# A change to a kernel

A Trainium2 kernel in raw Bass. Each change is traced through the code before it is run; then its result is given, and at the end why.

## The inputs

From the reference program:

~~~python
kernel_name = 'mk_cond_resid_d2_seqx_r2_655991'
_drawn_inputs = setup_inputs
def setup_inputs(seed: int=0):
    np.random.seed(seed)
    _w = jnp.asarray
    def _rec_inputs():
        import jax
        import jax.numpy as jnp
        _rk = jax.random.key(seed)
        x = -0.0003929 + 0.9999 * jax.random.normal(jax.random.fold_in(_rk, 1), (64, 128, 512), jnp.float32)
        _lenS = 128 - jax.random.randint(jax.random.fold_in(_rk, 7), (64,), 0, max(1, 128 // 4) + 1, jnp.int32)
        _lenS2 = 128 - jax.random.randint(jax.random.fold_in(_rk, 8), (64,), 0, max(1, 128 // 4) + 1, jnp.int32)
        itok_B_0_2 = jax.random.randint(jax.random.fold_in(_rk, 11), (64,), 0, 3, jnp.int32)
        itok_B_0_63 = jax.random.randint(jax.random.fold_in(_rk, 12), (64,), 0, 64, jnp.int32)
        return (x, itok_B_0_2, itok_B_0_63)
    x, itok_B_0_2, itok_B_0_63 = _rec_inputs()
    def _L0_cond_setup():
        import jax, jax.numpy as jnp
        import numpy as np
        NEG_INF = -1e+30
        key = jax.random.key(seed)
        k1, k2, k3, k4, k5 = jax.random.split(key, 5)
        B, S, D, A = (16, 512, 512, 128)
        hidden = jax.random.normal(k1, (B, S, D), dtype=jnp.float32)
        W1 = jax.random.normal(k2, (D, A), dtype=jnp.float32) / np.sqrt(D)
        b1 = jax.random.normal(k3, (A,), dtype=jnp.float32) * 0.01
        v = jax.random.normal(k4, (A,), dtype=jnp.float32) / np.sqrt(A)
        prompt_type_ids = jax.random.randint(k5, (B,), 0, 3, dtype=jnp.int32)
        return {'hidden': hidden, 'W1': W1, 'b1': b1, 'v': v, 'prompt_type_ids': prompt_type_ids}
    _L0_cond_all = _L0_cond_setup()
    _L0_cond_in = {k: v for k, v in _L0_cond_all.items() if k in ('W1', 'b1', 'v')}
    del _L0_cond_all
    def _L1_cond_setup():
        import jax, jax.numpy as jnp
        import numpy as np
        NUM_CATEGORIES = 64
        INPUT_DIM = 512
        HIDDEN_DIM = 512
        B = 128
        S = 64
        key = jax.random.key(seed)
        kx, kc, kw = jax.random.split(key, 3)
        x = jax.random.normal(kx, (B, S, INPUT_DIM), dtype=jnp.float32)
        cat_ids = jax.random.randint(kc, (B,), 0, NUM_CATEGORIES, dtype=jnp.int32)
        W = 0.02 * jax.random.normal(kw, (NUM_CATEGORIES, INPUT_DIM, HIDDEN_DIM), dtype=jnp.float32)
        b = jnp.zeros((NUM_CATEGORIES, HIDDEN_DIM), dtype=jnp.float32)
        return {'x': x, 'cat_ids': cat_ids, 'W': W, 'b': b}
    _L1_cond_all = _L1_cond_setup()
    _L1_cond_in = {k: v for k, v in _L1_cond_all.items() if k in ('W', 'b')}
    del _L1_cond_all
    return {'x': x, 'itok_B_0_2': itok_B_0_2, 'itok_B_0_63': itok_B_0_63, 'L0_cond_W1': _L0_cond_in['W1'], 'L0_cond_b1': _L0_cond_in['b1'], 'L0_cond_v': _L0_cond_in['v'], 'L1_cond_W': _L1_cond_in['W'], 'L1_cond_b': _L1_cond_in['b']}
def setup_inputs(seed=0):
    import zlib
    import numpy as np
    out = dict(_drawn_inputs(seed))
    spreads = {'L1_cond_b': (0.0, 0.1)}
    factors = {'L0_cond_W1': 4.115, 'L0_cond_b1': 8.0, 'L0_cond_v': 3.449}
    for name, (base, spread) in spreads.items():
        noise = np.random.default_rng([zlib.crc32(name.encode()), seed]).standard_normal(out[name].shape)
        drawn = base * np.exp(spread * noise) if base else spread * noise
        out[name] = jnp.asarray(drawn.astype(out[name].dtype))
    for name, factor in factors.items():
        out[name] = (out[name] * factor).astype(out[name].dtype)
    return out
~~~

## The kernel

This version passes the check below.

~~~python
from contextlib import ExitStack
import concourse.bass as bass
from concourse import mybir
ALU = mybir.AluOpType
ACT = mybir.ActivationFunctionType
AXIS_X = mybir.AxisListType.X
F32 = mybir.dt.float32
F32R = mybir.dt.float32r
BF16 = mybir.dt.bfloat16
I32 = mybir.dt.int32
MASKED = -1e30
def program(nc, xg, ids, w1, w, bias, out):
    GROUPS, P, DC, GS = xg.shape
    A = w1.shape[1] // DC
    C = w.shape[0]
    D = w.shape[3]
    S = P
    G = GS // S
    B = GROUPS * G
    assert A == P and w1.shape[1] == DC * A + 2 and D == DC * P and C == P // 2
    HALF = DC // 2
    NX, NT, NW, NH, NL, NZ, NO, NY = 3, 2, 5, 4, 3, 3, 4, 5
    WIDE = (1, 3)
    assert NO == G
    RAW = G
    ctx = ExitStack()
    with ctx:
        def sb(name, shape, dt):
            return ctx.enter_context(nc.sbuf_tensor(name, shape, dt))
        def bank(name):
            return ctx.enter_context(nc.psum_tensor(name, [P, 512], F32))
        def sem(name):
            return ctx.enter_context(nc.semaphore(name))
        x_raw = [sb(f"x_raw{i}", [P, DC, GS], F32) for i in range(NX)]
        xT_hi = [sb(f"xT_hi{i}", [P, DC, GS], F32R) for i in range(NT)]
        xT_lo = [sb(f"xT_lo{i}", [P, DC, GS], F32R) for i in range(NT)]
        w_raw = [sb(f"w_raw{i}", [P, DC, D], F32) for i in range(NW)]
        w_hi = [sb(f"w_hi{i}", [P, DC, D], F32R) for i in range(NH)]
        w_lo = [sb(f"w_lo{i}", [P, DC, D], F32R) for i in range(NL)]
        z_hi = [sb(f"z_hi{i}", [P, D], F32R) for i in range(NZ)]
        z_lo = [sb(f"z_lo{i}", [P, D], F32R) for i in range(NZ)]
        out_sb = [sb(f"out_sb{i}", [P, D], F32) for i in range(NO)]
        attn = sb("attn", [P, GS], F32)
        av_hi = sb("av_hi", [P, GS], F32R)
        av_lo = sb("av_lo", [P, GS], F32R)
        probs = sb("probs", [P, G, S], F32)
        mix_hi = [sb(f"mix_hi{i}", [P, G, S], F32R) for i in range(2)]
        mix_lo = [sb(f"mix_lo{i}", [P, G, S], F32R) for i in range(2)]
        w1_hi = sb("w1_hi", [P, DC, A], F32R)
        w1_lo = sb("w1_lo", [P, DC, A], F32R)
        b_both = sb("b_both", [P, D], F32R)
        b_raw = sb("b_raw", [P, D], F32)
        ident = sb("ident", [P, P], F32)
        ones = sb("ones", [P, P], F32R)
        warm = sb("warm", [P, 256], BF16)
        one_hot = sb("one_hot", [P, B], F32R)
        is_prefix = sb("is_prefix", [P, B], F32)
        is_postfix = sb("is_postfix", [P, B], F32)
        seen = sb("seen", [P, B], F32)
        cat_high = sb("cat_high", [P, B], F32)
        row_prefix = sb("row_prefix", [1, B], F32)
        row_postfix = sb("row_postfix", [1, B], F32)
        type_row = sb("type_row", [1, B], I32)
        ids_row = sb("ids_row", [1, 2 * B], I32)
        ids_all = sb("ids_all", [P, 2 * B], F32)
        cat_all = ids_all[:, 0:B]
        type_all = ids_all[:, B:2 * B]
        mask = [sb(f"mask{i}", [P, G, S], BF16) for i in range(2)]
        penalty = sb("penalty", [P, 3, S], BF16)
        ids_bf = sb("ids_bf", [1, 2 * B], BF16)
        ones_bf = sb("ones_bf", [1, P], BF16)
        w1_pack = sb("w1_pack", [P, DC * A + 2], F32)
        w1_raw = w1_pack[:, 0:DC * A].rearrange("p (c a) -> p c a", c=DC)
        b1_col = w1_pack[:, DC * A:DC * A + 1]
        v_col = w1_pack[:, DC * A + 1:DC * A + 2]
        neg_max = sb("neg_max", [P, G], F32)
        row_sum = sb("row_sum", [P, G], F32)
        row_div = sb("row_div", [P, G], F32)
        row_scale = sb("row_scale", [P, G], F32)
        row_i = sb("row_i", [P, 3], I32)
        row_f = sb("row_f", [P, 3], F32)
        table = sb("table", [P, 1], F32)
        ps_y = [bank(f"ps_y{i}") for i in range(NY)]
        ps_pre = bank("ps_pre")
        ps_scores = bank("ps_scores")
        ps_pT = bank("ps_pT")
        ids_in = sem("ids_in")
        w1_in = sem("w1_in")
        ids_bf_ready = sem("ids_bf_ready")
        ids_spread = sem("ids_spread")
        ids_ready = sem("ids_ready")
        b_low_in = sem("b_low_in")
        b_high_in = sem("b_high_in")
        x0_in = [sem(f"x0_in{h}") for h in range(2)]
        x_in = [sem(f"x_in{i}") for i in range(NX)]
        w_in = [sem(f"w_in{i}") for i in range(NW)]
        out_stored = [sem(f"out_stored{i}") for i in range(NO)]
        pool_step = sem("pool_step")
        consts_ready = sem("consts_ready")
        warm_ready = sem("warm_ready")
        ones_ready = sem("ones_ready")
        setup_step = sem("setup_step")
        kinds_step = sem("kinds_step")
        kinds_ready = sem("kinds_ready")
        row_f_ready = sem("row_f_ready")
        seen_ready = sem("seen_ready")
        w1_hi_ready = sem("w1_hi_ready")
        w1_lo_ready = sem("w1_lo_ready")
        b_hi_ready = sem("b_hi_ready")
        bias_ready = sem("bias_ready")
        wi_ready = sem("wi_ready")
        pool_wi_ready = sem("pool_wi_ready")
        w_hi_ready = sem("w_hi_ready")
        w_lo_ready = sem("w_lo_ready")
        xT_hi_ready = sem("xT_hi_ready")
        xT_lo_ready = sem("xT_lo_ready")
        pre_done = sem("pre_done")
        attn_ready = sem("attn_ready")
        av_hi_ready = sem("av_hi_ready")
        av_lo_ready = sem("av_lo_ready")
        scores_done = sem("scores_done")
        mask_ready = sem("mask_ready")
        neg_max_ready = sem("neg_max_ready")
        exp_ready = sem("exp_ready")
        div_ready = sem("div_ready")
        scale_ready = sem("scale_ready")
        probs_ready = sem("probs_ready")
        probsT_done = sem("probsT_done")
        mix_hi_ready = sem("mix_hi_ready")
        mix_lo_ready = sem("mix_lo_ready")
        xw_done = sem("xw_done")
        z_hi_ready = sem("z_hi_ready")
        z_lo_ready = sem("z_lo_ready")
        pz_done = sem("pz_done")
        out_ready = sem("out_ready")
        sum_ready = sem("sum_ready")
        wide_in = [sem(f"wide_in{i}") for i in range(G)]
        block = ctx.enter_context(nc.Block())
        halves = [slice(h * HALF, (h + 1) * HALF) for h in range(2)]
        def w_count(k):
            return k - RAW + 1
        def wi_count(k):
            return {3: 6, 4: 5}.get(k, k + 2 - pool_count(k - 1))
        def by_pool(k):
            return k > G and (k % G in (1, 2) or k % G == 0 and k > 2 * G)
        def pool_count(k):
            return sum(by_pool(i) for i in range(k + 1))
        def wide(k):
            return k % G in WIDE
        def sum_count(k):
            return sum(wide(i) for i in range(k + 1))
        def wait_out(engine, k):
            if wide(k):
                engine.wait_ge(sum_ready, sum_count(k))
            else:
                engine.wait_ge(out_ready, k + 1 - sum_count(k))
        @block.sync
        def _(sp):
            def load_w(k):
                cat = sp.value_load(ids_row[0:1, k:k + 1], min_val=0, max_val=C - 1)
                if k - NW >= RAW:
                    sp.wait_ge(w_lo_ready, w_count(k - NW))
                elif k >= NW:
                    sp.wait_ge(xw_done, k - NW + 1)
                sp.dma_start(w_raw[k % NW][:], w[bass.ds(cat, 1)].rearrange("a p c h -> p (a c) h"))\
                    .then_inc(w_in[k % NW], 16)
            def load_x(g):
                if g == NX:
                    sp.wait_ge(xw_done, RAW)
                elif g > NX:
                    sp.wait_ge(xT_lo_ready, g - NX)
                    sp.wait_ge(pre_done, g - NX + 1)
                sp.dma_start(x_raw[g % NX][:], xg[g]).then_inc(x_in[g % NX], 16)
            def store(k):
                wait_out(sp, k)
                sp.dma_start(out[k], out_sb[k % NO][:]).then_inc(out_stored[k % NO], 16)
            def load_wide(k):
                cat = sp.value_load(ids_row[0:1, k:k + 1], min_val=0, max_val=C - 1)
                if k >= NO:
                    sp.wait_ge(out_stored[k % NO], 16 * (k // NO))
                sp.dma_start(out_sb[k % NO][:], bias[bass.ds(cat, 1), :].to_broadcast([P, D])).then_inc(wide_in[k % G], 16)
            sp.dma_start(ids_row[:], ids.rearrange("(a n) -> a n", a=1)).then_inc(ids_in, 16)
            for h, c in enumerate(halves):
                sp.dma_start(x_raw[0][:, c, :], xg[0][:, c, :]).then_inc(x0_in[h], 16)
            sp.wait_ge(ids_in, 16)
            sp.wait_ge(x0_in[1], 16)
            load_w(1)
            load_w(2)
            load_x(1)
            load_w(4)
            load_w(3)
            load_w(5)
            sp.dma_start(b_raw[0:C, :], bias).then_inc(b_low_in, 16)
            sp.dma_start(b_raw[C:P, :], bias).then_inc(b_high_in, 16)
            load_x(2)
            load_w(6)
            load_wide(WIDE[0])
            load_wide(WIDE[1])
            for t in range(B + 3):
                g, b = t // G, t % G
                if t >= 3:
                    store(t - 3)
                if b == 3 and g + 3 < GROUPS:
                    load_x(g + 3)
                if b == 2 and 1 <= g < GROUPS:
                    load_wide(G * g + WIDE[0])
                if b == 0 and 2 <= g <= GROUPS:
                    load_wide(G * (g - 1) + WIDE[1])
                if t + 2 + NW < B:
                    load_w(t + 2 + NW)
            for slot in range(NO):
                sp.wait_ge(out_stored[slot], 16 * (B // NO + (1 if slot < B % NO else 0)))
        @block.gpsimd
        def _(pool):
            def add_identity(k):
                pool.wait_ge(w_in[k % NW], 16 * (k // NW + 1))
                if k % G == 1 and k - 2 > G:
                    pool.wait_ge(w_lo_ready, w_count(k - 2))
                elif k % G == 2 and k - 2 > G:
                    pool.wait_ge(av_lo_ready, k // G + 1)
                elif k % G == 0:
                    pool.wait_ge(w_lo_ready, w_count(k - 2))
                blocks = w_raw[k % NW][:].rearrange("p c (i j) -> p (c i) j", j=P)[:, ::DC + 1, :]
                eye = ident[:].rearrange("p (a j) -> p a j", a=1).to_broadcast([P, DC, P])
                nc.gpsimd.tensor_tensor(blocks, blocks, eye, ALU.add).then_inc(pool_wi_ready, 1)
            def mask_group(g):
                if g >= 2:
                    pool.wait_ge(neg_max_ready, g - 1)
                for i in range(G):
                    kind = pool.value_load(type_row[0:1, G * g + i:G * g + i + 1], min_val=0, max_val=2)
                    last = nc.gpsimd.tensor_copy(mask[g % 2][:, i:i + 1, :], penalty[:, bass.ds(kind, 1), :])
                last.then_inc(mask_ready, 1)
            nc.gpsimd.memset(ident[:], 0.0).then_inc(pool_step, 1)
            nc.gpsimd.memset(penalty[:], 0.0).then_inc(pool_step, 1)
            pool.wait_ge(pool_step, 2)
            nc.gpsimd.affine_select(out=ident[:], in_=ident[:], compare_op=ALU.not_equal, fill=1.0, base=0,
                                    pattern=[[-1, P]], channel_multiplier=1).then_inc(consts_ready, 1)
            nc.gpsimd.affine_select(out=penalty[:, 0, :], in_=penalty[:, 0, :], compare_op=ALU.is_ge,
                                    fill=MASKED, base=0, pattern=[[-1, S]], channel_multiplier=1)\
                .then_inc(consts_ready, 1)
            nc.gpsimd.affine_select(out=penalty[:, 1, :], in_=penalty[:, 1, :], compare_op=ALU.is_ge,
                                    fill=MASKED, base=0, pattern=[[1, S]], channel_multiplier=-1)\
                .then_inc(consts_ready, 1)
            nc.gpsimd.affine_select(out=penalty[:, 2, :], in_=penalty[:, 2, :], compare_op=ALU.not_equal,
                                    fill=MASKED, base=0, pattern=[[-1, S]], channel_multiplier=1)\
                .then_inc(consts_ready, 1)
            nc.gpsimd.iota(row_i[:, 0:1], pattern=[[0, 1]], base=2 - S, channel_multiplier=1)\
                .then_inc(consts_ready, 1)
            nc.gpsimd.iota(row_i[:, 1:2], pattern=[[0, 1]], base=1, channel_multiplier=-1)\
                .then_inc(consts_ready, 1)
            nc.gpsimd.iota(row_i[:, 2:3], pattern=[[0, 1]], base=0, channel_multiplier=1)\
                .then_inc(consts_ready, 1)
            pool.wait_ge(consts_ready, 7)
            pool.wait_ge(kinds_ready, 1)
            mask_group(0)
            mask_group(1)
            pool.wait_ge(seen_ready, 1)
            for g in range(GROUPS):
                if g >= 3:
                    add_identity(G * g)
                if g >= 1:
                    add_identity(G * g + 1)
                    add_identity(G * g + 2)
                pool.wait_ge(exp_ready, g + 1)
                if g >= 1:
                    pool.wait_ge(scale_ready, g)
                nc.gpsimd.tensor_tensor(row_div[:], row_sum[:], seen[:, G * g:G * (g + 1)], ALU.mult)\
                    .then_inc(div_ready, 1)
                if g + 2 < GROUPS:
                    mask_group(g + 2)
        @block.scalar
        def _(act):
            def split_xT_hi(g):
                act.wait_ge(x_in[g % NX], 16 * (g // NX + (1 if g % NX else 0)))
                if g > NT:
                    act.wait_ge(xw_done, G * (g - NT + 1))
                nc.scalar.activation(xT_hi[g % NT][:], x_raw[g % NX][:], ACT.Copy).then_inc(xT_hi_ready, 1)
            def split_w_hi(k):
                if by_pool(k):
                    act.wait_ge(pool_wi_ready, pool_count(k))
                else:
                    act.wait_ge(wi_ready, wi_count(k))
                if k - NH >= RAW:
                    act.wait_ge(xw_done, k - NH + 1)
                nc.scalar.activation(w_hi[k % NH][:], w_raw[k % NW][:], ACT.Copy).then_inc(w_hi_ready, 1)
            def tanh_group(g):
                act.wait_ge(pre_done, g + 1)
                if g >= 1:
                    act.wait_ge(scores_done, g)
                nc.scalar.activation(attn[:], ps_pre[:], ACT.Tanh, bias=b1_col).then_inc(attn_ready, 1)
                act.wait_ge(attn_ready, g + 1)
                nc.scalar.activation(av_hi[:], attn[:], ACT.Copy, scale=v_col).then_inc(av_hi_ready, 1)
            def exp_group(g):
                act.wait_ge(neg_max_ready, g + 1)
                if g >= 1:
                    act.wait_ge(probsT_done, g)
                for i in range(G):
                    last = nc.scalar.activation(probs[:, i, :], ps_scores[:, i * S:(i + 1) * S], ACT.Exp,
                                                bias=neg_max[:, i:i + 1], scale=-1.0, accum_out=row_sum[:, i:i + 1])
                last.then_inc(exp_ready, 1)
            def scale_group(g):
                act.wait_ge(scale_ready, g + 1)
                for i in range(G):
                    last = nc.scalar.activation(probs[:, i, :], probs[:, i, :], ACT.Copy, scale=row_scale[:, i:i + 1])
                last.then_inc(probs_ready, 1)
            def split_mix_hi(g):
                act.wait_ge(probsT_done, g + 1)
                if g >= 2:
                    act.wait_ge(pz_done, G * (g - 1))
                nc.scalar.activation(mix_hi[g % 2][:], ps_pT[:].rearrange("p (b j) -> p b j", b=G), ACT.Copy)\
                    .then_inc(mix_hi_ready, 1)
            def split_z_hi(k):
                act.wait_ge(xw_done, k + 1)
                if k >= NZ:
                    act.wait_ge(pz_done, k - NZ + 1)
                nc.scalar.activation(z_hi[k % NZ][:], ps_y[k % NY][:], ACT.Copy).then_inc(z_hi_ready, 1)
            def copy_out(k):
                act.wait_ge(pz_done, k + 1)
                if k >= NO:
                    act.wait_ge(out_stored[k % NO], 16 * (k // NO))
                nc.scalar.activation(out_sb[k % NO][:], ps_y[k % NY][:], ACT.Copy).then_inc(out_ready, 1)
            act.dma_start(w1_pack[:], w1).then_inc(w1_in, 16)
            act.wait_ge(warm_ready, 1)
            nc.scalar.activation(table[:], warm[:, 0:1], ACT.Tanh)
            act.wait_ge(ids_in, 16)
            cat_0 = act.value_load(ids_row[0:1, 0:1], min_val=0, max_val=C - 1)
            act.dma_start(w_raw[0][:], w[bass.ds(cat_0, 1)].rearrange("a p c h -> p (a c) h")).then_inc(w_in[0], 16)
            act.wait_ge(w1_in, 16)
            nc.scalar.activation(w1_hi[:], w1_raw, ACT.Copy).then_inc(w1_hi_ready, 1)
            tanh_group(0)
            split_z_hi(0)
            exp_group(0)
            scale_group(0)
            split_xT_hi(1)
            split_z_hi(1)
            split_w_hi(4)
            split_z_hi(2)
            split_mix_hi(0)
            tanh_group(1)
            act.wait_ge(b_low_in, 16)
            act.wait_ge(b_high_in, 16)
            nc.scalar.activation(b_both[:], b_raw[:], ACT.Copy).then_inc(b_hi_ready, 1)
            split_w_hi(5)
            split_xT_hi(2)
            exp_group(1)
            split_z_hi(3)
            copy_out(0)
            scale_group(1)
            split_w_hi(6)
            split_mix_hi(1)
            split_z_hi(4)
            copy_out(2)
            split_w_hi(7)
            split_z_hi(5)
            split_w_hi(8)
            tanh_group(2)
            split_w_hi(9)
            for k in range(G + 3, B + 3):
                g, b = k // G, k % G
                if k <= B:
                    split_z_hi(k - 1)
                if b == 0 and g < GROUPS:
                    scale_group(g)
                if b == 1 and g < GROUPS:
                    split_mix_hi(g)
                if b == 2 and g + 1 < GROUPS:
                    tanh_group(g + 1)
                if b == 3 and k + 3 < B:
                    split_w_hi(k + 3)
                if b == 3 and g + 1 < GROUPS:
                    exp_group(g + 1)
                if b == 0 and g + 1 < GROUPS:
                    split_xT_hi(g + 1)
                if not wide(k - 3):
                    copy_out(k - 3)
                if b != 3 and k + 3 < B:
                    split_w_hi(k + 3)
        @block.vector
        def _(dve):
            eye = ident[:].rearrange("p (a j) -> p a j", a=1)
            def diagonal(slot):
                return w_raw[slot][:].rearrange("p c (i j) -> p (c i) j", j=P)[:, ::DC + 1, :]
            def add_identity_0(h):
                dve.wait_ge(w_in[0], 16)
                blocks = diagonal(0)[:, halves[h], :]
                nc.vector.tensor_tensor(blocks, blocks, eye.to_broadcast([P, HALF, P]), ALU.add).then_inc(wi_ready, 1)
            def add_identity(k):
                dve.wait_ge(w_in[k % NW], 16 * (k // NW + 1))
                nc.vector.tensor_tensor(diagonal(k % NW), diagonal(k % NW), eye.to_broadcast([P, DC, P]), ALU.add)\
                    .then_inc(wi_ready, 1)
            def split_xT_lo(g):
                dve.wait_ge(xT_hi_ready, g)
                nc.vector.tensor_tensor(xT_lo[g % NT][:], x_raw[g % NX][:], xT_hi[g % NT][:].bitcast(F32),
                                        ALU.subtract).then_inc(xT_lo_ready, 1)
            def split_w_lo(k):
                dve.wait_ge(w_hi_ready, w_count(k))
                if k - NL >= RAW:
                    dve.wait_ge(xw_done, k - NL + 1)
                nc.vector.tensor_tensor(w_lo[k % NL][:], w_raw[k % NW][:], w_hi[k % NH][:].bitcast(F32),
                                        ALU.subtract).then_inc(w_lo_ready, 1)
            def split_av_lo(g):
                dve.wait_ge(av_hi_ready, g + 1)
                nc.vector.scalar_tensor_tensor(av_lo[:], attn[:], v_col, av_hi[:].bitcast(F32),
                                               ALU.mult, ALU.subtract).then_inc(av_lo_ready, 1)
            def max_group(g):
                dve.wait_ge(scores_done, g + 1)
                dve.wait_ge(mask_ready, g + 1)
                for i in range(G):
                    cell = ps_scores[:, i * S:(i + 1) * S]
                    last = nc.vector.tensor_tensor_reduce(cell, cell, mask[g % 2][:, i, :], -1.0, 3e38, ALU.add, ALU.min,
                                                          accum_out=neg_max[:, i:i + 1])
                last.then_inc(neg_max_ready, 1)
            def row_scale_group(g):
                dve.wait_ge(div_ready, g + 1)
                nc.vector.reciprocal(row_scale[:], row_div[:]).then_inc(scale_ready, 1)
            def split_mix_lo(g):
                dve.wait_ge(mix_hi_ready, g + 1)
                nc.vector.tensor_tensor(mix_lo[g % 2][:], ps_pT[:].rearrange("p (b j) -> p b j", b=G),
                                        mix_hi[g % 2][:].bitcast(F32), ALU.subtract).then_inc(mix_lo_ready, 1)
            def split_z_lo(k):
                dve.wait_ge(z_hi_ready, k + 1)
                nc.vector.tensor_tensor(z_lo[k % NZ][:], ps_y[k % NY][:], z_hi[k % NZ][:].bitcast(F32),
                                        ALU.subtract).then_inc(z_lo_ready, 1)
            def add_wide(k):
                dve.wait_ge(pz_done, k + 1)
                dve.wait_ge(wide_in[k % G], 16 * (k // G + 1))
                nc.vector.tensor_tensor(out_sb[k % NO][:], ps_y[k % NY][:], out_sb[k % NO][:], ALU.add)\
                    .then_inc(sum_ready, 1)
            nc.vector.memset(warm[:], 0.0).then_inc(warm_ready, 1)
            nc.vector.memset(ones_bf[:], 1.0).then_inc(ones_ready, 1)
            nc.vector.memset(ones[:].bitcast(F32), 1.0).then_inc(ones_ready, 1)
            dve.wait_ge(ids_in, 16)
            nc.vector.tensor_copy(ids_bf[:], ids_row[:]).then_inc(ids_bf_ready, 1)
            dve.wait_ge(ids_bf_ready, 1)
            nc.vector.tensor_scalar(row_prefix[:], ids_bf[:, B:2 * B], 0.0, -2.0, ALU.is_equal, ALU.mult)\
                .then_inc(kinds_step, 1)
            nc.vector.tensor_scalar(row_postfix[:], ids_bf[:, B:2 * B], 1.0, -1.0, ALU.is_equal, ALU.mult)\
                .then_inc(kinds_step, 1)
            dve.wait_ge(kinds_step, 2)
            nc.vector.scalar_tensor_tensor(type_row[:], row_prefix[:], 2.0, row_postfix[:], ALU.add, ALU.add)\
                .then_inc(kinds_ready, 1)
            dve.wait_ge(ids_spread, 1)
            nc.vector.tensor_copy(ids_all[:], ps_pT[:, 0:2 * B]).then_inc(ids_ready, 1)
            dve.wait_ge(consts_ready, 7)
            nc.vector.tensor_copy(row_f[:], row_i[:]).then_inc(row_f_ready, 1)
            dve.wait_ge(ids_ready, 1)
            nc.vector.tensor_scalar(is_prefix[:], type_all, 0.0, None, ALU.is_equal).then_inc(setup_step, 1)
            nc.vector.tensor_scalar(is_postfix[:], type_all, 1.0, None, ALU.is_equal).then_inc(setup_step, 1)
            dve.wait_ge(row_f_ready, 1)
            dve.wait_ge(setup_step, 2)
            nc.vector.tensor_scalar(is_prefix[:], is_prefix[:], row_f[:, 0:1], float(S - 1), ALU.mult, ALU.add)\
                .then_inc(setup_step, 1)
            dve.wait_ge(setup_step, 3)
            nc.vector.scalar_tensor_tensor(seen[:], is_postfix[:], row_f[:, 1:2], is_prefix[:],
                                           ALU.mult, ALU.add).then_inc(seen_ready, 1)
            nc.vector.tensor_scalar(cat_high[:], cat_all, float(C), row_f[:, 2:3], ALU.add, ALU.is_equal)\
                .then_inc(setup_step, 1)
            dve.wait_ge(setup_step, 4)
            nc.vector.scalar_tensor_tensor(one_hot[:], cat_all, row_f[:, 2:3], cat_high[:],
                                           ALU.is_equal, ALU.add).then_inc(bias_ready, 1)
            dve.wait_ge(w1_hi_ready, 1)
            nc.vector.tensor_tensor(w1_lo[:], w1_raw, w1_hi[:].bitcast(F32), ALU.subtract)\
                .then_inc(w1_lo_ready, 1)
            add_identity_0(0)
            add_identity_0(1)
            split_av_lo(0)
            add_identity(1)
            max_group(0)
            add_identity(2)
            split_z_lo(0)
            row_scale_group(0)
            add_identity(4)
            split_xT_lo(1)
            add_identity(3)
            split_w_lo(4)
            split_z_lo(1)
            split_mix_lo(0)
            split_av_lo(1)
            dve.wait_ge(b_hi_ready, 1)
            nc.vector.tensor_tensor(b_both[C:P, :], b_raw[C:P, :], b_both[C:P, :].bitcast(F32), ALU.subtract)\
                .then_inc(bias_ready, 1)
            split_z_lo(2)
            max_group(1)
            split_w_lo(5)
            row_scale_group(1)
            split_xT_lo(2)
            split_z_lo(3)
            add_identity(7)
            add_wide(WIDE[0])
            split_w_lo(6)
            split_mix_lo(1)
            split_z_lo(4)
            add_identity(8)
            split_w_lo(7)
            split_av_lo(2)
            split_z_lo(5)
            add_wide(WIDE[1])
            split_w_lo(8)
            for k in range(G + 3, B + 1):
                g, b = k // G, k % G
                if b == 3 and g + 1 < GROUPS:
                    max_group(g + 1)
                if b == 1 and g + 1 < GROUPS:
                    split_xT_lo(g + 1)
                if k + 2 < B:
                    split_w_lo(k + 2)
                if b == 1 and g < GROUPS:
                    split_mix_lo(g)
                if b == 2 and g + 1 < GROUPS:
                    split_av_lo(g + 1)
                split_z_lo(k - 1)
                if wide(k - 3):
                    add_wide(k - 3)
                if k + 4 < B and not by_pool(k + 4):
                    add_identity(k + 4)
                if b == 3 and g + 1 < GROUPS:
                    row_scale_group(g + 1)
            add_wide(B - 1)
        @block.tensor
        def _(pe):
            def hidden_raw(g):
                if g == 0:
                    pe.wait_ge(w1_in, 16)
                else:
                    pe.wait_ge(attn_ready, g)
                    pe.wait_ge(x_in[g], 16)
                for c in range(DC):
                    if g == 0 and c % HALF == 0:
                        pe.wait_ge(x0_in[c // HALF], 16)
                    last = nc.tensor.matmul(ps_pre[:], w1_pack[:, c * A:(c + 1) * A], x_raw[g][:, c, :],
                                            start=(c == 0), stop=(c == DC - 1))
                last.then_inc(pre_done, 1)
            def hidden(g):
                passes = [(w1_hi, xT_hi), (w1_hi, xT_lo), (w1_lo, xT_hi)]
                pe.wait_ge(attn_ready, g)
                pe.wait_ge(xT_lo_ready, g)
                pe.wait_ge(w1_lo_ready, 1)
                for c in range(DC):
                    for i, (wp, xp) in enumerate(passes):
                        last = nc.tensor.matmul(ps_pre[:], wp[:, c, :], xp[g % NT][:, c, :],
                                                start=(c == 0 and i == 0), stop=(c == DC - 1 and i == 2))
                last.then_inc(pre_done, 1)
            def scores_group(g):
                pe.wait_ge(av_hi_ready, g + 1)
                if g >= 1:
                    pe.wait_ge(exp_ready, g)
                nc.tensor.matmul(ps_scores[:], ones[:], av_hi[:], start=True, stop=False)
                pe.wait_ge(av_lo_ready, g + 1)
                nc.tensor.matmul(ps_scores[:], ones[:], av_lo[:], start=False, stop=True).then_inc(scores_done, 1)
            def transpose_probs(g):
                pe.wait_ge(probs_ready, g + 1)
                if g >= 1:
                    pe.wait_ge(mix_lo_ready, g)
                for i in range(G):
                    last = nc.tensor.transpose(ps_pT[:, i * S:(i + 1) * S], probs[:, i, :], ident[:])
                last.then_inc(probsT_done, 1)
            def xw_raw(k):
                for c in range(DC):
                    if k == 0 and c % HALF == 0:
                        pe.wait_ge(wi_ready, c // HALF + 1)
                    elif k >= 1 and c == 0:
                        pe.wait_ge(wi_ready, wi_count(k))
                    last = nc.tensor.matmul(ps_y[k][:], x_raw[0][:, c, k * S:(k + 1) * S], w_raw[k][:, c, :],
                                            start=(c == 0), stop=(c == DC - 1))
                last.then_inc(xw_done, 1)
            def xw(k):
                y, xs, q = ps_y[k % NY], slice((k % G) * S, (k % G + 1) * S), (k // G) % NT
                if k >= NY:
                    wait_out(pe, k - NY)
                pe.wait_ge(w_lo_ready, w_count(k))
                if k == RAW:
                    pe.wait_ge(xT_lo_ready, 1)
                for c in range(DC):
                    nc.tensor.matmul(y[:], xT_hi[q][:, c, xs], w_hi[k % NH][:, c, :], start=(c == 0), stop=False)
                    nc.tensor.matmul(y[:], xT_hi[q][:, c, xs], w_lo[k % NL][:, c, :], start=False, stop=False)
                    last = nc.tensor.matmul(y[:], xT_lo[q][:, c, xs], w_hi[k % NH][:, c, :],
                                            start=False, stop=(c == DC - 1))
                last.then_inc(xw_done, 1)
            def pz(k):
                g, b = k // G, k % G
                y = ps_y[k % NY]
                pe.wait_ge(z_lo_ready, k + 1)
                pe.wait_ge(mix_lo_ready, g + 1)
                mh, ml = mix_hi[g % 2][:, b, :], mix_lo[g % 2][:, b, :]
                nc.tensor.matmul(y[:], mh, z_hi[k % NZ][:], start=False, stop=False, skip_group_check=True)
                nc.tensor.matmul(y[:], ml, z_hi[k % NZ][:], start=False, stop=False, skip_group_check=True)
                last = nc.tensor.matmul(y[:], mh, z_lo[k % NZ][:], start=False, stop=wide(k), skip_group_check=True)
                if wide(k):
                    last.then_inc(pz_done, 1)
                    return
                nc.tensor.matmul(y[:], one_hot[:, k:k + 1].to_broadcast([P, P]), b_both[:],
                                 start=False, stop=True, skip_group_check=True).then_inc(pz_done, 1)
            def warm_up(products):
                for _ in range(products):
                    nc.tensor.matmul(ps_y[NY - 1][:, 0:256], warm[:, 0:P], warm[:], start=True, stop=True)
            pe.wait_ge(warm_ready, 1)
            warm_up(9)
            pe.wait_ge(ones_ready, 2)
            pe.wait_ge(ids_bf_ready, 1)
            nc.tensor.matmul(ps_pT[:, 0:2 * B], ones_bf[:], ids_bf[:], start=True, stop=True)\
                .then_inc(ids_spread, 1)
            warm_up(10)
            hidden_raw(0)
            pe.wait_ge(consts_ready, 7)
            xw_raw(0)
            scores_group(0)
            xw_raw(1)
            xw_raw(2)
            transpose_probs(0)
            hidden_raw(1)
            xw_raw(3)
            scores_group(1)
            pe.wait_ge(bias_ready, 2)
            pz(0)
            pz(1)
            for k in range(G, B + 2):
                g, b = k // G, k % G
                if k < B:
                    xw(k)
                pz(k - 2)
                if k < B and b == 0:
                    transpose_probs(g)
                if b == 1 and g + 1 < GROUPS:
                    hidden(g + 1)
                if b == 2 and g + 1 < GROUPS:
                    scores_group(g + 1)
_INS = ["x", "itok_B_0_2", "itok_B_0_63", "L0_cond_W1", "L0_cond_b1", "L0_cond_v", "L1_cond_W", "L1_cond_b"]
def kernel(**inputs):
    import numpy as np
    import concourse.bacc as bacc
    from concourse.bass_utils import run_bass_kernel_spmd
    nc = bacc.Bacc("TRN2", target_bir_lowering=False, num_devices=1)
    given = {name: np.asarray(inputs[name]) for name in _INS}
    B, S, D = given["x"].shape
    shape = given["x"].shape
    given["x"] = given["x"].reshape(B // 4, 4, S, D // 128, 128).transpose(0, 4, 3, 1, 2)\
        .reshape(B // 4, 128, D // 128, 4 * S)
    w1 = given.pop("L0_cond_W1")
    w1 = w1.reshape(D // 128, 128, w1.shape[1]).transpose(1, 0, 2).reshape(128, -1)
    given["W1_b1_v"] = np.concatenate([w1, given.pop("L0_cond_b1")[:, None], given.pop("L0_cond_v")[:, None]], axis=1)
    given["ids"] = np.concatenate([given.pop("itok_B_0_63"), given.pop("itok_B_0_2")])
    w = given["L1_cond_W"]
    given["L1_cond_W"] = w.reshape(w.shape[0], D // 128, 128, w.shape[2]).transpose(0, 2, 1, 3)
    arrays, args = {}, []
    for name in ("x", "ids", "W1_b1_v", "L1_cond_W", "L1_cond_b"):
        a = np.ascontiguousarray(given[name])
        arrays[f"in_{name}"] = a
        args.append(nc.dram_tensor(f"in_{name}", a.shape, mybir.dt.from_np(a.dtype), kind="ExternalInput").ap())
    out = nc.dram_tensor("out", shape, F32, kind="ExternalOutput").ap()
    program(nc, *args, out)
    r = run_bass_kernel_spmd(nc, [arrays], core_ids=[0])
    return r.results[0]["out"]
~~~

## The check

Each version is built for the chip and then run in the instruction-level simulator with its race detector on. The run must end, and the outputs must be finite and agree with the reference within bounds. A version can fail by a data race, a semaphore race, a deadlock, NaN or inf, wrong values, a read of memory that it has not written, or a refusal by the build. The simulator fills memory that was never written with NaN and refuses most reads of bytes that still belong to an earlier tile.

## Change 1, to the kernel above

~~~diff
--- before.py
+++ after.py
@@ -20,7 +20,7 @@
     assert A == P and w1.shape[1] == DC * A + 2 and D == DC * P and C == P // 2
     HALF = DC // 2
     NX, NT, NW, NH, NL, NZ, NO, NY = 3, 2, 5, 4, 3, 3, 4, 5
-    WIDE = (1, 3)
+    WIDE = 1
     assert NO == G
     RAW = G
     ctx = ExitStack()
@@ -134,7 +134,8 @@
         pz_done = sem("pz_done")
         out_ready = sem("out_ready")
         sum_ready = sem("sum_ready")
-        wide_in = [sem(f"wide_in{i}") for i in range(G)]
+        wide_in = [sem(f"wide_in{i}") for i in range(WIDE + 1)]
+        last_half_ready = sem("last_half_ready")
         block = ctx.enter_context(nc.Block())
         halves = [slice(h * HALF, (h + 1) * HALF) for h in range(2)]
         def w_count(k):
@@ -142,11 +143,12 @@
         def wi_count(k):
             return {3: 6, 4: 5}.get(k, k + 2 - pool_count(k - 1))
         def by_pool(k):
-            return k > G and (k % G in (1, 2) or k % G == 0 and k > 2 * G)
+            return k > G and k % G in (1, 2)
         def pool_count(k):
-            return sum(by_pool(i) for i in range(k + 1))
+            return max(k // G - 1, 0) * 2 + (min(k % G, 2) if k > G else 0)
+        assert all(pool_count(k) == sum(by_pool(i) for i in range(k + 1)) for k in range(B))
         def wide(k):
-            return k % G in WIDE
+            return k % G == WIDE or k == B - G
         def sum_count(k):
             return sum(wide(i) for i in range(k + 1))
         def wait_out(engine, k):
@@ -173,6 +175,8 @@
                 sp.dma_start(x_raw[g % NX][:], xg[g]).then_inc(x_in[g % NX], 16)
             def store(k):
                 wait_out(sp, k)
+                if k == B - 1:
+                    sp.wait_ge(last_half_ready, 1)
                 sp.dma_start(out[k], out_sb[k % NO][:]).then_inc(out_stored[k % NO], 16)
             def load_wide(k):
                 cat = sp.value_load(ids_row[0:1, k:k + 1], min_val=0, max_val=C - 1)
@@ -194,8 +198,7 @@
             sp.dma_start(b_raw[C:P, :], bias).then_inc(b_high_in, 16)
             load_x(2)
             load_w(6)
-            load_wide(WIDE[0])
-            load_wide(WIDE[1])
+            load_wide(WIDE)
             for t in range(B + 3):
                 g, b = t // G, t % G
                 if t >= 3:
@@ -203,9 +206,9 @@
                 if b == 3 and g + 3 < GROUPS:
                     load_x(g + 3)
                 if b == 2 and 1 <= g < GROUPS:
-                    load_wide(G * g + WIDE[0])
-                if b == 0 and 2 <= g <= GROUPS:
-                    load_wide(G * (g - 1) + WIDE[1])
+                    load_wide(G * g + WIDE)
+                if t == B - G + 1:
+                    load_wide(B - G)
                 if t + 2 + NW < B:
                     load_w(t + 2 + NW)
             for slot in range(NO):
@@ -218,8 +221,6 @@
                     pool.wait_ge(w_lo_ready, w_count(k - 2))
                 elif k % G == 2 and k - 2 > G:
                     pool.wait_ge(av_lo_ready, k // G + 1)
-                elif k % G == 0:
-                    pool.wait_ge(w_lo_ready, w_count(k - 2))
                 blocks = w_raw[k % NW][:].rearrange("p c (i j) -> p (c i) j", j=P)[:, ::DC + 1, :]
                 eye = ident[:].rearrange("p (a j) -> p a j", a=1).to_broadcast([P, DC, P])
                 nc.gpsimd.tensor_tensor(blocks, blocks, eye, ALU.add).then_inc(pool_wi_ready, 1)
@@ -256,8 +257,6 @@
             mask_group(1)
             pool.wait_ge(seen_ready, 1)
             for g in range(GROUPS):
-                if g >= 3:
-                    add_identity(G * g)
                 if g >= 1:
                     add_identity(G * g + 1)
                     add_identity(G * g + 2)
@@ -318,7 +317,8 @@
                 act.wait_ge(pz_done, k + 1)
                 if k >= NO:
                     act.wait_ge(out_stored[k % NO], 16 * (k // NO))
-                nc.scalar.activation(out_sb[k % NO][:], ps_y[k % NY][:], ACT.Copy).then_inc(out_ready, 1)
+                cols = slice(0, D) if k < B - 1 else slice(0, D // 2)
+                nc.scalar.activation(out_sb[k % NO][:, cols], ps_y[k % NY][:, cols], ACT.Copy).then_inc(out_ready, 1)
             act.dma_start(w1_pack[:], w1).then_inc(w1_in, 16)
             act.wait_ge(warm_ready, 1)
             nc.scalar.activation(table[:], warm[:, 0:1], ACT.Tanh)
@@ -354,6 +354,7 @@
             split_z_hi(5)
             split_w_hi(8)
             tanh_group(2)
+            copy_out(3)
             split_w_hi(9)
             for k in range(G + 3, B + 3):
                 g, b = k // G, k % G
@@ -423,9 +424,14 @@
                                         ALU.subtract).then_inc(z_lo_ready, 1)
             def add_wide(k):
                 dve.wait_ge(pz_done, k + 1)
-                dve.wait_ge(wide_in[k % G], 16 * (k // G + 1))
+                dve.wait_ge(wide_in[k % G], 16 * (k // G + 1 if k % G == WIDE else 1))
                 nc.vector.tensor_tensor(out_sb[k % NO][:], ps_y[k % NY][:], out_sb[k % NO][:], ALU.add)\
                     .then_inc(sum_ready, 1)
+            def copy_last_half():
+                k, cols = B - 1, slice(D // 2, D)
+                dve.wait_ge(pz_done, k + 1)
+                dve.wait_ge(out_stored[k % NO], 16 * (k // NO))
+                nc.vector.tensor_copy(out_sb[k % NO][:, cols], ps_y[k % NY][:, cols]).then_inc(last_half_ready, 1)
             nc.vector.memset(warm[:], 0.0).then_inc(warm_ready, 1)
             nc.vector.memset(ones_bf[:], 1.0).then_inc(ones_ready, 1)
             nc.vector.memset(ones[:].bitcast(F32), 1.0).then_inc(ones_ready, 1)
@@ -486,7 +492,7 @@
             split_xT_lo(2)
             split_z_lo(3)
             add_identity(7)
-            add_wide(WIDE[0])
+            add_wide(WIDE)
             split_w_lo(6)
             split_mix_lo(1)
             split_z_lo(4)
@@ -494,7 +500,6 @@
             split_w_lo(7)
             split_av_lo(2)
             split_z_lo(5)
-            add_wide(WIDE[1])
             split_w_lo(8)
             for k in range(G + 3, B + 1):
                 g, b = k // G, k % G
@@ -515,7 +520,7 @@
                     add_identity(k + 4)
                 if b == 3 and g + 1 < GROUPS:
                     row_scale_group(g + 1)
-            add_wide(B - 1)
+            copy_last_half()
         @block.tensor
         def _(pe):
             def hidden_raw(g):
~~~

### Trace

1. The diff, hunk by hunk.
- `WIDE` goes from `(1, 3)` to `1`.
- `wide_in` shrinks to two semaphores; `last_half_ready` is new.
- `by_pool` loses its k % 4 == 0 case, and `pool_count` becomes a closed form with an assert.
- `wide(k)` holds for k % 4 == 1 and for k = 60.
- `store(63)` also waits on `last_half_ready`.
- SP: one `load_wide(1)` before the loop, `load_wide(4g+1)` at b == 2, and `load_wide(60)` at t == 61.
- Pool: the k % 4 == 0 branch and its calls go.
- ACT: `copy_out(63)` writes columns 0:256 only, and `copy_out(3)` is added.
- DVE: `add_wide` gets a new count, `add_wide(3)` goes, and `copy_last_half` (bank `ps_y3`, `out_sb3`) replaces `add_wide(B - 1)`.

2. Constants: B = 64, G = 4, GROUPS = 16, NO = 4, NY = 5, NW = 5. Does the assert hold? The closed form gives 0 at k = 4, then 1 at 5, 2 at 6, 2 at 7, 2 at 8, 3 at 9, 4 at 10. At 63 it is 14*2 + 2 = 30. Counting 5, 6, 9, 10, ..., 61, 62 gives 15 pairs, which is 30. The assert holds.

3. Who adds the identity for k = 12, 16, ...? The DVE loop line `if k + 4 < B and not by_pool(k + 4)` now picks them up: trip 7 does 11, trip 8 does 12, trip 56 does 60. The prologue does 0 (twice), 1, 2, 4, 3, 7, 8, so `wi_ready` reads 4 after k = 2, 5 after k = 4, 6 after k = 3, 7 after k = 7, 8 after k = 8, then 9 for 11 and 10 for 12. `wi_count(7)` = 9 - 2 = 7, `wi_count(8)` = 10 - 2 = 8, `wi_count(11)` = 13 - 4 = 9, `wi_count(12)` = 14 - 4 = 10, and `wi_count(63)` = 65 - 30 = 35. The total is 34 non-pool blocks plus one extra half, 35. The counts match.

4. Can DVE stall on `add_identity(12)`? It waits `w_in[2] >= 48`, set by `load_w(12)` at SP t = 5, which itself waits `w_lo_ready >= 4` (k = 7, in the DVE prologue). Before it SP needs `store(2)`, out_ready 2, from `copy_out(2)` in the ACT prologue. ACT reads block 12 in `split_w_hi(12)` at its trip 9, after DVE trip 8. DVE trip 8 needs `w_hi(10)` (ACT trip 7) and `z_hi(7)` (ACT trip 8). No cycle. In general `add_identity(k + 4)` in DVE trip k needs SP t = k - 3, which asks for `w_lo(k-1)` and output k - 6, both earlier.

5. Does removing the Pool branch drop a needed wait? Its `w_lo_ready` wait belonged to the removed blocks. For k = 9 the branch `k % G == 1 and k - 2 > G` remains, and k = 10 keeps `av_lo_ready`. The overwrite of `w_raw` is protected in `load_w` by `w_lo_ready >= w_count(k - NW)`, and `w_lo` follows `w_hi`, which follows the identity. Closed.

6. Output counts. ACT order of `copy_out` is 0, 2, 3, 4, 6, 7, 8, 10, ... and the loop covers k - 3 = 4..63 without the wide ones. `wait_out(3)` asks out_ready 4 - 1 = 3, the third copy. `wait_out(4)` asks 4. `sum_count(59)` is 15, `sum_count(60)` 16, `sum_count(61)` 17. `wait_out(62)` asks 63 - 17 = 46 and `wait_out(63)` asks 47; the copies total 64 - 17 = 47. DVE sums run 1, 5, ..., 57, then 60 at trip 63 and 61 at trip 64, 17 in all, in the same order.

7. Does `copy_out(3)` in the ACT prologue block? It waits `pz_done >= 4`, and `pz(3)` is in PE trip 5 ahead of `hidden(2)`. `tanh_group(2)` just before it waits for `pre_done >= 3` from `hidden(2)`, so pz(3) has been done. PE's `xw(8)` waits out_ready 3, and ACT reaches it without `xw(8)`: `split_w_hi(8)` asks `wi_ready` 8 and `xw_done` 5, and `split_z_hi(5)` asks `xw_done` 6. No cycle.

8. `load_wide(60)`: at t = 61 SP does `store(58)` and then waits `out_stored[0] >= 240`. Slot 0 stores 0, 4, ..., 56 are 15, so 240; `store(56)` ran at t = 59. The bias row lands in `out_sb0`, `wide_in[0]` reaches 16, and `add_wide(60)` waits 16 * 1. `wide_in[1]` for k = 61 waits 16 * 16 = 256; loads 1, 5, ..., 61 are 16. Indices 0 and 1 fit the two-entry list. Each next load on `wide_in[1]` waits for the store of the previous sum, so no increment from a later load can meet an earlier wait.

9. Tail order. `store(58)` needs `copy_out(58)` at ACT trip 61, from `pz(58)` in PE trip 60. DVE trip 63 needs `z_hi(62)`, hence `xw(62)`, hence `wait_out(57)`, sum 15, done in DVE trip 60. `pz(60)` is in PE trip 62. `xw(63)` waits for output 58. Nothing there waits on `add_wide(60)`. Trip 64 gives `split_z_lo(63)`, then `add_wide(61)`, then `copy_last_half`, which waits `pz_done >= 64` and `out_stored[3] >= 240` (stores 3..59, 15). `store(59)` is at t = 62. No cycle.

10. Bias product: `pz(k)` returns early only for wide k. For 3, 7, ..., 63 the one-hot product now runs, after the wait `bias_ready >= 2` ahead of `pz(0)`; for 60 the bias comes from `out_sb0`. Each output gets its bias once, and `stop` falls on the last product in both forms.

11. `out_sb3` for k = 63: ACT writes 0:256 and DVE 256:512, fp32, SBUF, disjoint. `store(63)` waits out_ready 47 and `last_half_ready` 1, so no byte is sent unwritten. DVE's PSUM source and SBUF destination are legal.

12. Do these two halves conflict in PSUM? Both read bank `ps_y3` (63 % 5 = 3), all partitions, after the same `pz_done >= 64`, with nothing between them. The Trainium skill (PSUM page) says that two different engines on one bank and quadrant at the same time raise a collision, reads against reads included, even at disjoint columns. On silicon this is a real hazard. As a data race it is read against read, with no writer: the last PE write is `pz(63)`, ordered before both. Whether the simulator's detector flags two reads of one bank cannot be settled from the lines; it remains the open risk.

13. Did DVE lean on the removed waits of `add_wide(4g+3)`? `mix_lo` is ordered through `mix_hi_ready` (ACT waited `pz_done`), `z_lo` through `z_hi_ready`, `xT_lo` through `xT_hi_ready`, and `w_lo` by its own `xw_done`. Bank reuse by PE goes through `wait_out(pe, k - NY)`, now by out_ready for k % 4 == 3. Closed.

14. Weighing: counts, slots and orders all close. The riskiest new access is the pair of tail reads of `ps_y3`, closed against PE writes by `dve.wait_ge(pz_done, k + 1)` and for the store by `sp.wait_ge(last_half_ready, 1)`. The forecast is a pass, with a bank conflict between the two reads as the main alternative.

Verdict before the run: it passes the check (chance of passing: 77 in 100).

### Result

The version failed with a data race.

~~~text
PsumBankConflict: PSUM bank conflict (core 0): DVE READ(ps_y3) and the earlier Activation READ(ps_y3) both use PSUM bank 3, partitions 0-31, and nothing orders them: the earlier instruction is Activation instruction #367 and engine DVE is only synchronized with Activation instructions through #365.
Prior Instruction I-3493 : ACT Activation wait:S[out_stored3]>=240 out=[dt.float32@out_sb3_set:[[512, 128], [1, 256]]] in=[dt.float32@ps_y3_set:[[512, 128], [1, 256]], 0, 1, 0] func=ActivationFunctionType.Copy  update:S[out_ready]++1
Current Instruction I-4175 : DVE TensorCopy wait:S[out_stored3]>=240 out=[dt.float32@out_sb3_set+256:[[512, 128], [1, 256]]] in=[dt.float32@ps_y3_set+256:[[512, 128], [1, 256]]]  update:S[last_half_ready]++1
~~~

## Trying a fix

Step 12 found this: `copy_last_half` and `copy_out(63)` read bank `ps_y3` unordered; the message has DVE synchronized with Activation only through #365, the read being #367. A repair must order DVE after `out_ready` 47, which `wait_out(dve, k)` supplies while both halves remain.

~~~diff
--- before.py
+++ after.py
@@ -430,4 +430,5 @@
             def copy_last_half():
                 k, cols = B - 1, slice(D // 2, D)
+                wait_out(dve, k)
                 dve.wait_ge(pz_done, k + 1)
                 dve.wait_ge(out_stored[k % NO], 16 * (k // NO))
~~~

For k = 63, `wait_out` asks `out_ready` for 64 - 17 = 47, the increment of ACT's last copy, so its read ends before DVE starts. ACT's copy waits only for `pz(63)` and `store(59)`, and `pz(63)` needs `split_z_lo(63)`, which DVE issues earlier, so no cycle forms. `store(63)` keeps both waits. The remaining risk is a fault in the last stores hidden by this stop; the counts there close, so a pass is likely. Chance of passing: 95 in 100.

The patched version passed the check.

The run confirms that `wait_out(dve, k)` orders the two reads of `ps_y3` and that no second fault was hidden behind the first; the patched version was not run on a chip. Ordering DVE after ACT was not the only possible repair, as the "must" of the try has it: with `copy_out(63)` waiting for `last_half_ready` instead, the two reads would be ordered as well. The patch cures the fault. It gives up the overlap of the two tail halves, which now run one after the other, while both halves and the rest of the change stay.

## Why change 1 failed

The deciding rule is in the Trainium skill's PSUM page: two different engines on one bank and quadrant need an order, even read against read at disjoint columns. Before the change, `add_wide(B - 1)` on DVE was the only instruction to evacuate output 63.

A chip would be harmed when the reads overlap, which is likely since both start on the same two conditions. That page reports `PSUM_COLLISION` and mostly wrong data for colliding readers.

The trace in hindsight. Step 12 reached the exact pair and the page's rule, then left the outcome open: "Whether the simulator's detector flags two reads of one bank cannot be settled from the lines". The check's failure list does not name a PSUM bank conflict, but the result shows that the detector reports one as a data race, reads included. A hazard already called real on silicon was reason enough to forecast a failure.

Step 14 closed the tail reads "against PE writes by `dve.wait_ge(pz_done, k + 1)`", a line that orders nothing between ACT and DVE, and still forecast a pass. The waits of `copy_out(63)` and `copy_last_half`, the same in both, showed before the run that no order existed.

The count of 47 copies in step 6 holds on a recount, and it is the count on which the patched version relies.

To carry over. When a change splits the evacuation of one PSUM bank between ACT and DVE, look for an order between their accesses wherever they share a quadrant, either a direct wait or one through another engine; disjoint columns and the absence of a writer do not make concurrent reads of one bank and quadrant legal.
